# A change to a kernel

A Trainium2 kernel in raw Bass. Each change is traced through the code before it is run; then its result is given, and at the end why.

## The inputs

From the reference program:

~~~python
kernel_name = 'mk_flamingo_gated_d1_seqx_r8_3ce19a'
~~~

The reference program's inputs, by name, type and shape:

~~~text
x: float32 [64, 64, 128]
ctx_1024: float32 [64, 64, 128]
mask_Bx1xS2_if1: int32 [64, 1, 64]
g_xattn: float32 [1]
g_ffn: float32 [1]
L0_xattn_Wq: float32 [128, 128]
L0_xattn_bq: float32 [128]
L0_xattn_Wk: float32 [128, 128]
L0_xattn_bk: float32 [128]
L0_xattn_Wv: float32 [128, 128]
L0_xattn_bv: float32 [128]
L0_xattn_Wo: float32 [128, 128]
L0_xattn_bo: float32 [128]
L0_ffn_W1: float32 [8, 128, 512]
L0_ffn_b1: float32 [8, 512]
L0_ffn_W2: float32 [8, 512, 128]
L0_ffn_b2: float32 [8, 128]
L0_ffn_Wr: float32 [128, 8]
L0_ffn_br: float32 [8]
~~~

## The kernel

This version passes the check below. Parts that the changes do not touch are left out, as marked.

~~~python
import math
from contextlib import ExitStack
import numpy as np
import concourse.bass as bass
from concourse import mybir
F32 = mybir.dt.float32
F16 = mybir.dt.float16
I32 = mybir.dt.int32
ALU = mybir.AluOpType
ACT = mybir.ActivationFunctionType
AX = mybir.AxisListType
PE_ENGINE, SP_ENGINE = mybir.EngineType.PE, mybir.EngineType.SP
P = 128
B, S, D = 64, 64, 128
H, HD = 16, 8
T = B * S // P
NE, FF = 8, 512
FC = FF // P
NS = T + NE - 1
NA = 4
STK = 32
ROW_MASK = 25
MASKED = -60000.0
SCALE = 1.0 / math.sqrt(HD)
# ... lines 25 to 30 stand in the diff
ROW = 144
R_LOGIT, R_MEAN, R_VAR, R_STD, R_GATE, R_ID = 128, 136, 137, 138, 139, 140
CAP = 33 * P
SORTED = NE * CAP + P
GRP = 4
CHUNKS = ((0, 4), (4, 8), (8, 16), (16, 24), (24, 32))
GROUPS = ((0, 6), (6, 13), (13, 20), (20, 27), (27, 32))
EARLY = 2
SPLIT = GROUPS[EARLY][1]
N1 = math.ceil((SPLIT * P - NE * (P - 1)) / P)
# ... lines 41 to 47 stand in the diff
K_ID, K_TRI, K_ONE, K_EXP, K_SEL, K_BASE, NCH = 0, 128, 256, 384, 1408, 2432, 2440
def constants():
    f = np.zeros((P, NCF), np.float32)
    h = np.zeros((P, NCH), np.float16)
    r = np.arange(P)
    f[:, C_ID:C_ID + P] = np.eye(P)
    half = HD // 2
    div = np.exp(np.arange(half, dtype=np.float32) * np.float32(-(math.log(10000.0) / half)))
    ang = (np.arange(S, dtype=np.float32)[:, None] * div[None, :]).astype(np.float32)
    cos, sin = np.cos(ang.astype(np.float64)), np.sin(ang.astype(np.float64))
    c = np.repeat(cos, 2, axis=1)
    s = np.stack([-sin, sin], axis=-1).reshape(S, HD)
    f[:, C_COS:C_COS + HD] = np.tile(c, (P // S, 1))
    f[:, C_SIN:C_SIN + HD] = np.tile(s, (P // S, 1))
# ... lines 62 to 75 left out
        for hh in range(2):
# ... lines 77 to 80 left out
def wait(eng, sem, n):
    if n > 0:
        eng.wait_ge(sem, n)
def alone(eng, passed):
    eng.sem_inc(passed, 1)
def build(nc, x, ctx_t, mask, g_x, g_f, Wq, bq, Wk, bk, Wv, bv, Wo, bo, W1, W1r, W2, b2, Wr, br,
          x_t, WoN, const_f, const_h, const_i, rows, out):
    stack = ExitStack()
    with stack:
        def sb(name, shape, dt=F32):
            return stack.enter_context(nc.sbuf_tensor(name, shape, dt))
# ... lines 92 to 96 left out
        ident = cf[:, C_ID:C_ID + P]
        cos_t = cf[:, C_COS:C_COS + HD]
        sin_t = cf[:, C_SIN:C_SIN + HD]
        ident_h = ch[:, K_ID:K_ID + P]
# ... lines 101 to 105 left out
        pick = exp_h[:, 0, :]
# ... lines 107 to 112 left out
        id_wr = sb("id_wr", [P, QX])
        wo_t = sb("wo_t", [P, D])
        wo_n = sb("wo_n", [P, D])
        wo_x = sb("wo_x", [P, QX])
        bq_bc = sb("bq_bc", [P, D])
# ... lines 118 to 123 left out
        c_bc = sb("c_bc", [P, D])
        c_h = sb("c_h", [P, QX], F16)
        gates = sb("gates", [P, 2])
        tg = sb("tg", [P, 2])
        warm = sb("warm", [P, 2])
# ... lines 129 to 134 left out
        w1_h = sb("w1_h", [P, NE, FF], F16)
        w1_l = sb("w1_l", [P, NE, FF], F16)
# ... lines 137 to 139 left out
        b2_h = sb("b2_h", [P, D], F16)
        x_all = sb("x_all", [P, T, ROW])
        x_int = x_all[:, :, :].bitcast(I32)
# ... lines 143 to 147 left out
        rstd = sb("rstd", [P, T, 1])
        qk = sb("qk", [P, 2, 2 * D])
        rot = sb("rot", [P, 2, 2 * D])
        rot_s = sb("rot_s", [P, 2, 2 * D])
        WIN = 2 * H * STK + 8
        stk = sb("stk", [P, 2, WIN], F16)
# ... lines 154 to 160 stand in the diff
        rden = sb("rden", [P, 2, H])
        on = sb("on", [P, 2, D])
        onT = sb("onT", [P, 2, P])
        st6b = sb("st6b", [P, 2, 6])
# ... lines 165 to 174 left out
        oh = sb("oh", [P, T + len(GROUPS) + 1, NE], F16)
# ... lines 176 to 199 left out
        gT = sb("gT", [P, 2, 2, P], F16)
        hT = sb("hT", [P, 2, FC, P])
        fin = sb("fin", [P, FRING, D])
        ps = [stack.enter_context(nc.psum_tensor(f"ps{i}", [P, 1024], F32)) for i in range(4)]
        bank = [ps[i // 2][:, 512 * (i % 2):512 * (i % 2) + 512] for i in range(8)]
        ps_st = ps[0]
        ps_s = ps[1]
        ps_onT = bank[4][:, 0:P]
        ps_op = bank[4][:, P:P + QX]
# ... lines 209 to 215 stand in the diff
        ps_kv = bank[6][:, 2 * D:4 * D]
        ps_o = bank[7][:, 0:2 * P]
        s_wq, s_wkv, s_wr, s_const, s_cf, s_mk, s_qb, s_kb, s_vo, s_late, s_bld, s_ids = (sem(n) for n in (
            "wq_loaded", "wkv_loaded", "wr_loaded", "const16_loaded", "const32_loaded", "mask_loaded", "query_bias_loaded",
# ... lines 220 to 224 left out
        (s_avg, s_kz, s_z0, s_z1, s_bq, s_mn, s_mb, s_means, s_wc, s_ks, s_tg, s_prep, s_c, s_cs, s_bh, s_idc,
         s_blank, s_oh0, s_wow) = (sem(n) for n in (
# ... lines 227 to 230 left out
        s_vz, s_v1, s_kz2, s_cz = sem("value_buffers_zeroed"), sem("value_ones_made"), sem("kbd_second_half_zeroed"), sem("output_bias_zeroed")
        s_wox, s_const2, s_idw, s_zb = sem("output_router_made"), sem("selectors_loaded"), sem("identity_copied"), sem("expert_biases_zeroed")
        kbd_ld = [sem(f"kbd_loaded{i}") for i in range(RING)]
        (bn_s, bn_a, rv1, rs1, qkv_done, qe_ev, lx_ev, k_ev, v_ev, rope1, rope2, rope_done, hi_done, lo_done, mrow,
         stk_done, kT_ev, qT_ev, s_done, mx_done, mxT_done, mxT_ev, st_done, p_rdy, pv_done, rden_done,
         on_done, onT_done, onT_ev, op_done, x2_done, bn2_s, bn2_a) = (sem(n) for n in (
# ... lines 237 to 241 left out
        (g_var, g_std, g_step, g_dif, g_exp, g_oh, g_sum, g_rank, g_dest, g_gate, g_end, g_endi, g_off, g_te, g_read) = (
            sem(n) for n in (
                "route_var_eps", "route_rstd", "route_step", "route_differences", "route_exp", "route_onehot",
                "route_counted", "route_ranks", "route_places", "route_gates", "route_ends", "route_ends_copied",
                "tile_offsets", "tile_experts", "route_ranks_read"))
# ... lines 247 to 250 left out
        f_z, f_T, f_hi, f_lo, f_h, f_gelu, f_y, f_fin = (sem(n) for n in (
# ... lines 252 to 272 left out
        def live(t):
            return 0 <= t < T
        def tile(u):
            return 0 <= u < NS
        def t_bank(u):
            return 6 if u < 4 else 6 + u % 2
# ... lines 279 to 284 left out
        def out_step(u):
            return F0 + 5 + u // 2 if u < 3 else min(max(SCATTER_AT) - 2 + u, STEPS - 1)
        def used(which, u):
            return max((v + 1 for v in range(u) if which(v) == which(u)), default=0)
        def sum_at(g):
# ... lines 290 to 299 stand in the diff
        def _(sp):
            sp.dma_start(wq_t[:, :], Wq).then_inc(s_wq, 16)
            sp.dma_start(wr_n[:, :], Wr).then_inc(s_wr, 16)
            a, b = CHUNKS[0]
            sp.dma_start(x_all[:, a:b, 0:D], x_d[:, a:b, :]).then_inc(s_x[0], 16)
# ... lines 305 to 309 left out
            sp.dma_start(bq_bc[:, :], vec(bq).partition_broadcast(P)).then_inc(s_qb, 16)
            sp.dma_start(ch[:, K_EXP + P:], const_h[:, K_EXP + P:]).then_inc(s_const2, 16)
            a, b = CHUNKS[1]
            sp.dma_start(x_all[:, a:b, 0:D], x_d[:, a:b, :]).then_inc(s_x[1], 16)
            sp.dma_start(wo_t[:, :], Wo).then_inc(s_vo, 16)
            sp.dma_start(wo_n[:, :], WoN).then_inc(s_vo, 16)
            sp.dma_start(bv_bc[:, :], vec(bv).partition_broadcast(P)).then_inc(s_vo, 16)
            sp.dma_start(bo_col[:, :], bo.rearrange("(p o) -> p o", o=1)).then_inc(s_vo, 16)
            sp.dma_start(gates[:, 0:1], vec(g_x).partition_broadcast(P)).then_inc(s_late, 16)
            sp.dma_start(gates[:, 1:2], vec(g_f).partition_broadcast(P)).then_inc(s_late, 16)
            sp.dma_start(br_bc[:, :], vec(br).partition_broadcast(P)).then_inc(s_late, 16)
            a, b = CHUNKS[2]
            sp.dma_start(x_all[:, a:b, 0:D], x_d[:, a:b, :]).then_inc(s_x[2], 16)
            def rows_of(c):
                a, b = CHUNKS[c]
                sp.dma_start(x_all[:, a:b, 0:D], x_d[:, a:b, :]).then_inc(s_x[c], 16)
# ... lines 326 to 331 left out
            def step(i):
                t = i - 1
                if live(t):
                    s, par = t % RING, t % 2
# ... lines 336 to 340 left out
                    wait(sp, st_done, t - RING + 1)
                    alone(sp, sp_passed)
                    for g in range(4):
                        r = slice(STK * g, STK * g + STK)
                        sp.dma_start(kbd[r, s, g // 2, :, g % 2, :],
                                     kT[r, par, :, :].rearrange("p a (b k) -> p (a b) k", b=2)).then_inc(kbd_ld[s], 16)
# ... lines 347 to 358 left out
                        sp.dma_start(b2_f[r:r + NE, :], b2).then_inc(s_bld, 16)
                if i in EXPERT_AT:
                    e = EXPERT_AT[i]
                    wait(sp, s_w1lo, e - 1)
# ... lines 363 to 368 stand in the diff
                wait(sp, f_fin, t - GOT + 1)
                alone(sp, sp_passed)
                if t >= GOT:
                    u = t - GOT
# ... lines 373 to 375 left out
            def offsets(t, b):
                return nc.values_load_multi_w_load_instructions(
                    off_i[0:1, t:min(t + 8, b)], engines=[SP_ENGINE], min_val=0, max_val=SORTED - P,
                    skip_runtime_bounds_check_because="a tile starts in the region of its expert or on the last blank rows")[1]
# ... lines 380 to 387 left out
            sp.wait_ge(g_sent[0], 16 * SPLIT)
# ... lines 389 to 401 left out
            sp.wait_ge(g_sent[1], 16 * (T - SPLIT))
# ... lines 403 to 407 left out
        def _(pool):
            pool.memset(avg[:, :], 1.0 / P).then_inc(s_avg, 1)
            pool.memset(vx[:, :, :, :, :], 0.0).then_inc(s_vz, 1)
            pool.memset(kbd[:, 0:2, :, :, :, :], 0.0).then_inc(s_kz, 1)
            pool.wait_ge(s_cf, 16)
            def rstd_of(c):
                ts = slice(c * GRP, (c + 1) * GRP)
                pool.wait_ge(rv1, c + 1)
                pool.tensor_tensor(rstd[:, ts, :], rvar[:, ts, :],
                                   cf[:, C_POW:C_POW + 1].rearrange("p (o n) -> p o n", o=1).broadcast_to([P, GRP, 1]),
                                   ALU.pow).then_inc(rs1, 1)
# ... lines 419 to 437 left out
            def step(i):
                t = i - 1
                if live(t):
                    par = t % 2
                    pool.wait_ge(hi_done, 2 * t + 2)
                    wait(pool, stk_done, t - 1)
                    f = rot[:, par, :].rearrange("p (h d) -> p h d", d=HD)
                    win = heads(stk[:, par, :], 0, 2 * H)
                    pool.tensor_tensor(win[:, :, 16:24], f, win[:, :, 8:16], ALU.subtract).then_inc(lo_done, 1)
# ... lines 447 to 449 left out
                if live(t):
                    par = t % 2
                    pool.wait_ge(qe_ev, t + 1)
                    pool.wait_ge(k_ev, t + 1)
                    wait(pool, hi_done, 2 * t - 2)
                    wait(pool, lo_done, t - 1)
# ... lines 456 to 458 left out
                    pool.tensor_tensor(rot[:, par, :].rearrange("p (h d) -> p h d", d=HD), f, over_h(cos_t, 2 * H),
                                       ALU.mult).then_inc(rope1, 1)
                    pool.tensor_tensor(rot_s[:, par, :].rearrange("p (h c two) -> p h c two", c=HD // 2, two=2),
                                       qk[:, par, :].rearrange("p (h c two) -> p h c two", c=HD // 2, two=2)[:, :, :, ::-1],
                                       sin_p, ALU.mult).then_inc(rope2, 1)
                    pool.wait_ge(rope2, t + 1)
                    pool.tensor_tensor(rot[:, par, :], rot[:, par, :], rot_s[:, par, :], ALU.add).then_inc(rope_done, 1)
# ... lines 466 to 469 left out
                if i == 4:
# ... lines 471 to 473 left out
                    pool.memset(x_all[:, :, R_ID:ROW], 0.0).then_inc(s_idc, 1)
                for u in range(NS):
# ... lines 476 to 479 left out
                    pool.indirect_dma_start(
                        out=out_d, out_offset=bass.IndirectOffsetOnAxis(ap=got_i[:, u % GOT, R_ID:R_ID + 1], axis=0),
                        in_=fin[:, u % FRING, :], in_offset=None,
                        bounds_check=B * S - 1, oob_is_err=False).then_inc(f_st[pair(u) % (FRING // 2)], 16)
# ... lines 484 to 487 left out
        def _(act):
# ... lines 489 to 492 left out
            act.dma_start(cf[:, :], const_f).then_inc(s_cf, 16)
            act.dma_start(ch[:, 0:K_EXP + P], const_h[:, 0:K_EXP + P]).then_inc(s_const, 16)
            a, b = CHUNKS[1]
            act.dma_start(xt_all[:, a:b, :], xt_d[:, a:b, :]).then_inc(s_xt[1], 16)
# ... lines 497 to 516 stand in the diff
                    wait(act, f_h, u - 1)
# ... lines 518 to 524 stand in the diff
                        act.wait_ge(s_mb, 2)
                    wait(act, rope2, t - 1)
                    act.activation(qk[:, par, D:2 * D], ps_kv[:, 0:D], ACT.Identity, scale=mask_s[:, t:t + 1]).then_inc(k_ev, 1)
                    if t == 0:
                        act.wait_ge(s_z1, 5)
# ... lines 530 to 536 stand in the diff
                if live(t):
                    act.wait_ge(stk_done, t + 1)
                    if t >= 2:
                        act.wait_ge(kbd_ld[(t - 2) % RING], ((t - 2) // RING + 1) * 64)
                    act.activation(kT[:, t % 2, :, :].rearrange("p a n -> p (a n)"), ps_stk[:, NA * P:2 * NA * P], ACT.Copy
                                   ).then_inc(kT_ev, 1)
# ... lines 543 to 560 stand in the diff
                    act.activation(onT[:, t % 2, :], ps_onT, ACT.Copy).then_inc(onT_ev, 1)
                if i - 2 in EXPERT_AT:
                    e = EXPERT_AT[i - 2]
                    act.wait_ge(s_w1c, e + 1)
                    act.activation(w1_h[:, e, :], w1_f[:, e % 2, :], ACT.Copy, scale=W_SCALE).then_inc(s_w1hi, 1)
                if i - 2 in GROUP_AT:
                    g = GROUP_AT[i - 2]
                    a, b = GROUPS[g]
                    act.wait_ge(g_dif, g + 1)
                    act.activation(lexp[:, a:b, :], ldif[:, a:b, :], ACT.Exp).then_inc(g_exp, 1)
                u = i - F0 - 1
                if tile(u):
                    act.wait_ge(f_h, u + 1)
                    wait(act, f_y, u - 1)
                    act.activation(hT[:, u % 2, :, :].rearrange("p c n -> p (c n)"), bank[2 + u % 2], ACT.Gelu,
                                   scale=1.0 / W_SCALE).then_inc(f_gelu, 1)
            pipeline(step)
        @block.tensor
        def _(pe):
# ... lines 580 to 582 left out
            pe.matmul(bank[0][:, 0:D], avg[:, :], wq_t[:, :], start=True, stop=True)
            pe.matmul(bank[0][:, D:QX], avg[:, :], wr_n[:, :], start=True, stop=True).then_inc(s_means, 1)
            def rank_of(g):
                a, b = GROUPS[g]
                n = b - a
                pe.wait_ge(g_oh, g + 1)
                pe.wait_ge(g_sum, g + 1)
                wait(pe, g_read, g)
                o = ps_rank[:, 0:n * NE].rearrange("p (t e) -> p t e", e=NE)
                pe.matmul(o, tri_h, oh[:, oh_at(g), :], start=True, stop=False)
                for m in range(n - 1):
                    k = n - 1 - m
                    pe.matmul(o[:, m + 1:n, :], ones_h,
                              oh[:, sum_at(g) + 1 + m:sum_at(g) + 2 + m, :].broadcast_to([P, k, NE]), start=False, stop=False)
                mm = pe.matmul(o, ones_h, oh[:, sum_at(g):sum_at(g) + 1, :].broadcast_to([P, n, NE]), start=False, stop=True)
                if g in (EARLY, len(GROUPS) - 1):
                    mm = pe.matmul(ps_end, ones_h, oh[:, sum_at(g + 1), :], start=True, stop=True)
                mm.then_inc(g_rank, 1)
# ... lines 601 to 610 left out
            def rows_transposed(u):
                if u == 0:
                    pe.wait_ge(s_w1lo, NE)
                    pe.wait_ge(s_w2ld, 16 * NE)
                    pe.wait_ge(s_bh, 3)
                    pe.wait_ge(v_ev, 4 * T)
                if u == 5:
                    pe.wait_ge(on_done, T)
                pe.wait_ge(f_z, u + 1)
                if u < 6:
                    wait(pe, f_lo, used(t_bank, u))
                pe.transpose(bank[t_bank(u)][:, 0:P], z[:, u % 2, :], ident).then_inc(f_T, 1)
            def first_layer(u):
                e, par = experts[u], u % 2
                if u == 0:
                    pe.wait_ge(mx_done, T)
                pe.wait_ge(f_lo, u + 1)
                for c in range(FC):
                    o = bank[2 + par][:, P * c:P * c + P]
                    w_h = w1_h[:, bass.ds(e, 1), P * c:P * c + P].rearrange("p o n -> p (o n)")
                    w_l = w1_l[:, bass.ds(e, 1), P * c:P * c + P].rearrange("p o n -> p (o n)")
                    pe.matmul(o, w_h, gT[:, par, 0, :], start=True, stop=False)
                    pe.matmul(o, w_h, gT[:, par, 1, :], start=False, stop=False)
                    mm = pe.matmul(o, w_l, gT[:, par, 0, :], start=False, stop=True)
# ... lines 635 to 642 stand in the diff
                if u < 6 or u == NS - 1:
                    wait(pe, f_fin, used(y_bank, u))
                o = bank[y_bank(u)][:, 0:D]
                one = exp_h[:, bass.ds(e, 1), :].rearrange("p o n -> p (o n)")
                pe.matmul(o, one, b2_h[:, :], start=True, stop=False)
                for c in range(FC):
                    mm = pe.matmul(o, hT[:, par, c, :], w2_f[:, bass.ds(e, 1), c, :].rearrange("p o n -> p (o n)"),
                                   start=False, stop=(c == FC - 1))
                mm.then_inc(f_y, 1)
            def step(i):
                t = i
                if live(t):
                    par = t % 2
# ... lines 656 to 662 left out
                        pe.wait_ge(s_xt[c], 32)
                    wait(pe, v_ev, 4 * t)
                    wait(pe, lx_ev, t)
# ... lines 666 to 678 stand in the diff
                        for a in range(NA):
# ... lines 680 to 724 stand in the diff
                    if t == 0:
                        pe.wait_ge(s_const2, 16)
                    pe.wait_ge(mxT_ev, t + 1)
                    wait(pe, p_rdy, t)
                    for j in range(8):
                        pe.matmul(ps_st[:, P * j:P * j + P], sel_h[:, j, :], mxT[:, par, :], start=True, stop=False)
                        for b in range(2):
                            c = P * j + S * b
                            mm = pe.matmul(ps_st[:, c:c + S],
# ... lines 734 to 765 stand in the diff
            dve.memset(bk_f[:, :], 0.0).then_inc(s_z0, 1)
            dve.memset(bk_h[:, :], 0.0).then_inc(s_z1, 1)
            dve.memset(stk[:, :, :], 0.0).then_inc(s_z1, 1)
            dve.wait_ge(s_z1, 2)
            for par in range(2):
                dve.memset(q_stack(par)[:, :, ROW_MASK:ROW_MASK + 1], 1.0).then_inc(s_z1, 1)
            dve.memset(mx[:, :, :], 0.0).then_inc(s_z1, 1)
            dve.memset(kbd[:, 2:RING, :, :, :, :], 0.0).then_inc(s_kz2, 1)
            dve.wait_ge(s_z1, 5)
            def stats_of(t):
                if t == CHUNKS[chunk_of(t)][0]:
                    dve.wait_ge(s_x[chunk_of(t)], 16)
                dve.bn_stats(st6[:, t % 2, :], x_all[:, t, 0:D]).then_inc(bn_s, 1)
                dve.wait_ge(bn_s, t + 1)
                dve.bn_aggr(mv[:, t, :], st6[:, t % 2, :]).then_inc(bn_a, 1)
                if t % GRP == GRP - 1:
                    dve.wait_ge(bn_a, t + 1)
                    ts = slice(t + 1 - GRP, t + 1)
                    dve.tensor_scalar(rvar[:, ts, :], mv[:, ts, 1:2], EPS, None, ALU.add).then_inc(rv1, 1)
# ... lines 785 to 787 left out
            for hh in range(2):
                dve.memset(vx[64 * hh:64 * hh + 64, :, :, :, 16 * hh + HD:16 * hh + HD + 1], 1.0).then_inc(s_v1, 1)
            dve.wait_ge(s_means, 1)
            dve.tensor_tensor(wqx[:, 0:D], wq_t[:, :], bank[0][:, 0:D], ALU.subtract).then_inc(s_wc, 1)
            dve.tensor_tensor(wqx[:, D:QX], wr_n[:, :], bank[0][:, D:QX], ALU.subtract).then_inc(s_wc, 1)
            dve.tensor_tensor(id_wr[:, P:QX], wr_n[:, :], bank[0][:, D:QX], ALU.subtract).then_inc(s_wc, 1)
            dve.wait_ge(s_kb, 32)
            up, low = slice(0, 64), slice(32, 64)
            dve.tensor_scalar(bk_h[up, :], bk_f[up, :], W_SCALE, None, ALU.mult).then_inc(s_bq, 1)
            dve.wait_ge(s_bq, 1)
            dve.scalar_tensor_tensor(out=bk_h[low, :], in0=bk_f[low, :], scalar=W_SCALE, in1=bk_h[low, :],
                                     op0=ALU.mult, op1=ALU.subtract).then_inc(s_bq, 1)
# ... lines 800 to 804 left out
            dve.tensor_scalar(mask_b[:, :], mask_f[:, :], 1.0, -MASKED, ALU.subtract, ALU.mult).then_inc(s_mb, 1)
            dve.tensor_scalar(mask_s[:, :], mask_f[:, :], 1.0 / W_SCALE, None, ALU.mult).then_inc(s_mb, 1)
            def output_bias():
                dve.wait_ge(s_cf, 16)
                dve.wait_ge(s_vo, 64)
                dve.tensor_copy(id_wr[:, 0:P], ident).then_inc(s_idw, 1)
                dve.tensor_tensor(c_tmp[:, :], wo_n[:, :], bv_bc[:, :], ALU.mult).then_inc(s_prep, 1)
                dve.wait_ge(s_prep, 1)
                dve.tensor_reduce(c_col[:, 0:1], c_tmp[:, :], AX.X, ALU.add).then_inc(s_prep, 1)
                dve.wait_ge(s_prep, 2)
                dve.tensor_scalar(c_col[:, 1:2], c_col[:, 0:1], bo_col[:, :], None, ALU.add).then_inc(s_prep, 1)
                dve.wait_ge(s_prep, 3)
                dve.wait_ge(s_tg, 1)
                dve.tensor_scalar(c_col[:, 2:3], c_col[:, 1:2], tg[:, 0:1], None, ALU.mult).then_inc(s_prep, 1)
                dve.wait_ge(s_prep, 4)
# ... lines 820 to 832 stand in the diff
                dve.wait_ge(s_bh, 1)
                lo = slice(32, 32 + NE)
                dve.tensor_tensor(b2_h[lo, :], b2_f[lo, :], b2_h[lo, :], ALU.subtract).then_inc(s_bh, 1)
# ... lines 836 to 845 left out
            def group(g):
                a, b = GROUPS[g]
                return slice(a, b), b - a
            def route_var(g):
                ts, n = group(g)
                dve.wait_ge(bn2_a, GROUPS[g][1])
                dve.tensor_scalar(rvar2[:, ts, :], x_all[:, ts, R_VAR:R_VAR + 1], EPS, None, ALU.add).then_inc(g_var, 1)
            def route_scaled(g):
                ts, n = group(g)
                dve.wait_ge(g_std, g + 1)
                dve.tensor_tensor(logit[:, ts, :], x_all[:, ts, R_LOGIT:R_LOGIT + NE],
                                  x_all[:, ts, R_STD:R_STD + 1].broadcast_to([P, n, NE]), ALU.mult).then_inc(r_logit, 1)
            def route_logits(g):
# ... lines 859 to 863 left out
                dve.tensor_tensor(logit[:, ts, :], logit[:, ts, :], over_t(br_bc[:, :], n), ALU.add).then_inc(r_logit, 1)
            def route_max(g):
                ts, n = group(g)
                dve.wait_ge(r_logit, 3 * g + 2)
                dve.tensor_reduce(lmax[:, ts], logit[:, ts, :], AX.X, ALU.max).then_inc(r_logit, 1)
            def route_dif(g):
                ts, n = group(g)
                dve.wait_ge(r_logit, 3 * g + 3)
                dve.tensor_tensor(ldif[:, ts, :], logit[:, ts, :], over_e(lmax[:, ts], n), ALU.subtract).then_inc(g_dif, 1)
# ... lines 873 to 878 left out
            def route_first(g):
                ts, n = group(g)
                dve.wait_ge(r_first, 2 * g + 1)
                dve.tensor_reduce(cmax[:, ts], cand[:, ts, :], AX.X, ALU.max).then_inc(r_first, 1)
# ... lines 883 to 886 left out
            def route_count(g):
                dve.wait_ge(g_oh, g + 1)
                wait(dve, g_sum, g)
                with nc.allow_low_precision(reason="whole numbers up to 33 * 8 + 32"):
                    dve.tensor_reduce(oh[:, sum_at(g + 1), :], oh[:, sum_at(g):sum_at(g + 1), :].rearrange("p t e -> p e t"),
                                      AX.X, ALU.add).then_inc(g_sum, 1)
            def route_place(g):
                ts, n = group(g)
                dve.wait_ge(g_rank, g + 1)
                if g in (EARLY, len(GROUPS) - 1):
                    k = int(g > EARLY)
                    dve.tensor_copy(end_f[:, k, :], ps_end).then_inc(g_end, 1)
                    if k == 1:
                        dve.tensor_copy(end_i[:, :], ps_end).then_inc(g_endi, 1)
                dve.tensor_tensor(place[:, ts, :], ps_rank[:, 0:n * NE].rearrange("p (t e) -> p t e", e=NE),
                                  oh[:, oh_at(g), :], ALU.mult).then_inc(g_read, 1)
# ... lines 903 to 953 left out
            def tile_offsets(k):
                n, ts, tc = table_span(k)
                then(dve.tensor_reduce(off_f[:, 0, ts], off_c[:, ts, :], AX.X, ALU.add))
                if k == 0:
                    dve.scalar_tensor_tensor(out=off_i[:, ts], in0=cf[0:1, C_IOTA:C_IOTA + n], scalar=float(P),
                                             in1=off_f[:, 0, ts], op0=ALU.mult, op1=ALU.add).then_inc(g_off, 1)
# ... lines 960 to 962 left out
            def tile_experts(k):
# ... lines 964 to 969 left out
                with nc.allow_low_precision(reason="whole numbers below 8 ** 8"):
                    dve.tensor_reduce(te_w[:, wa:wb], te_q[:, wa:wb, :, :].rearrange("p w j e -> p w (j e)"), AX.X, ALU.add
                                      ).then_inc(g_te, 1)
            def tiles_begun():
                then(dve.tensor_scalar(started[:, 0:NE], base[:, 0, 1, 4:4 + NE], float(N1), None, ALU.min))
                then(dve.tensor_tensor(done[:, :], started[:, 1:NE + 1], started[:, 0:NE], ALU.subtract))
                dve.tensor_scalar(room[:, :], done[:, 1:NE], float(P), float(CAP), ALU.mult, ALU.add)
                then(dve.tensor_scalar(first[:, N1:NS], cf[0:1, C_IOTA:C_IOTA + N2], done[0:1, 0:1], float(P), ALU.add, ALU.mult))
            def step(i):
                before, after, third = (GROUP_AT.get(i - n) for n in (1, 2, 3))
                u = i - F0
                if tile(u):
                    s = u % GOT
                    dve.wait_ge(f_got[pair(u) % (GOT // 2)], pair_count(u, GOT // 2))
                    wait(dve, f_T, u - 1)
                    dve.tensor_scalar(z[:, u % 2, 0:D - 1], got[:, s, 0:D - 1], got[:, s, R_MEAN:R_MEAN + 1],
                                      got[:, s, R_STD:R_STD + 1], ALU.subtract, ALU.mult).then_inc(f_z, 1)
                u = i - F0 - 1
                if tile(u):
                    dve.wait_ge(f_hi, u + 1)
# ... lines 990 to 996 stand in the diff
                    o_ps = ps_o.rearrange("p (h c) -> p h c", c=16)
                    dve.reciprocal(rden[:, t % 2, :], o_ps[:, :, HD]).then_inc(rden_done, 1)
                    dve.wait_ge(rden_done, t + 1)
                    wait(dve, onT_done, t - 1)
# ... lines 1001 to 1015 stand in the diff
                    dve.tensor_tensor(w1_f[:, e % 2, :], w1_f[:, e % 2, :], w1_r[:, e % 2, :], ALU.subtract).then_inc(s_w1c, 1)
                if i - 3 in EXPERT_AT:
                    e = EXPERT_AT[i - 3]
# ... lines 1019 to 1039 stand in the diff
                    route_cand(after)
                if third is not None:
                    route_sum(third)
                    route_dest(third)
                for t in STATS_AT.get(i, ()):
                    stats_of(t)
                if before is not None:
                    route_logits(before)
                if after is not None:
                    route_first(after)
                if third is not None:
                    route_recip(third)
                if before is not None:
                    route_max(before)
                if after is not None:
                    route_onehot(after)
                if third is not None:
                    route_gates(third)
                if before is not None:
# ... lines 1059 to 1070 stand in the diff
                    dve.wait_ge(rope_done, t + 1)
                    wait(dve, stk_done, t - 1)
                    win = heads(stk[:, par, :], 0, 2 * H)
                    f = rot[:, par, :].rearrange("p (h d) -> p h d", d=HD)
                    q_f, k_f = (f[:, w * H:w * H + H, :].rearrange("p h (o d) -> p h o d", o=1).broadcast_to([P, H, 2, HD])
                                for w in range(2))
# ... lines 1077 to 1087 stand in the diff
                if i == 8:
                    dve.wait_ge(s_ids, 16)
                    dve.wait_ge(s_idc, 1)
                    dve.tensor_copy(x_int[:, :, R_ID], ids[:, :]).then_inc(s_idc, 1)
# ... lines 1092 to 1096 left out
                if i == F0 - 4:
                    tile_counts(0)
                    tile_starts(0)
                if i == F0 - 3:
# ... lines 1101 to 1103 left out
                if i == F0 - 2:
                    tiles_begun()
                last = max(GROUP_AT) + 3
# ... lines 1107 to 1117 left out
                if tile(u):
# ... lines 1119 to 1123 left out
                    dve.scalar_tensor_tensor(out=fin[:, s, :], in0=bank[y_bank(u)][:, 0:D],
                                             scalar=got[:, u % GOT, R_GATE:R_GATE + 1], in1=got[:, u % GOT, 0:D],
                                             op0=ALU.mult, op1=ALU.add).then_inc(f_fin, 1)
# ... lines 1127 to 1154 left out
~~~

## The check

Each version is built for the chip and then run in the instruction-level simulator with its race detector on. The run must end, and the outputs must be finite and agree with the reference within bounds. A version can fail by a data race, a semaphore race, a deadlock, NaN or inf, wrong values, a read of memory that it has not written, or a refusal by the build. The simulator fills memory that was never written with NaN and refuses most reads of bytes that still belong to an earlier tile.

## Change 1, to the kernel above

~~~diff
--- before.py
+++ after.py
@@ -25,6 +25,7 @@
 EPS = 1e-5
 OUT_OF_RANGE = 8192
 RING = 4
+VRING = 5
 GOT = 20
 W_SCALE = 64.0
 QX = D + NE
@@ -41,7 +42,7 @@
 N2 = NS - N1
 PACK = 8
 W1N, W2N = math.ceil(N1 / PACK), math.ceil(N2 / PACK)
-F0 = SPLIT + 14
+F0 = SPLIT + 13
 STEPS = F0 + NS + 3
 FRING = 20
 C_ID, C_COS, C_SIN, C_IOTA, C_REV, C_POW, C_EPS, C_OCT, NCF = 0, 128, 136, 144, 184, 192, 193, 194, 202
@@ -154,7 +155,7 @@
         kT = sb("kT", [P, 2, NA, P], F16)
         qT = sb("qT", [P, RING, NA, P], F16)
         kbd = sb("kbd", [P, RING, 2, 2 * NA, 2, S], F16)
-        vx = sb("vx", [P, RING, 2, 8, 32])
+        vx = sb("vx", [P, VRING, 2, 8, 32])
         mx = sb("mx", [P, 2, P], F16)
         mxT = sb("mxT", [P, 2, P], F16)
         pr = sb("pr", [P, 2, 8, 2, S])
@@ -209,7 +210,7 @@
         ps_rank = bank[4][:, 272:272 + 8 * NE]
         ps_end = bank[4][:, 344:344 + NE]
         ps_stk = bank[5].bitcast(F16)
-        ps_mx = bank[5].bitcast(F16)[:, 0:P]
+        ps_mx = bank[4].bitcast(F16)[:, 2 * 352:2 * 352 + P]
         ps_q = bank[6][:, 0:D]
         ps_lx = bank[6][:, D:QX]
         ps_qx = bank[6][:, 0:QX]
@@ -290,10 +291,10 @@
             return (GROUPS[g][0] if g < len(GROUPS) else T) + g
         def oh_at(g):
             return slice(sum_at(g) + 1, sum_at(g + 1))
-        GROUP_AT = {b - 1 + 6: g for g, (a, b) in enumerate(GROUPS)}
+        GROUP_AT = {b - 1 + 5: g for g, (a, b) in enumerate(GROUPS)}
         STATS_AT = {i: (4 + 2 * i, 5 + 2 * i) if i < 4 else (i + 8,) for i in range(T - 8)}
         RSTD_AT = {1: 1, 3: 2, 7: 3, 11: 4, 15: 5, 19: 6, 23: 7}
-        SCATTER_AT = {**{i: 1 for i in (*range(15, 21), *range(22, 32))}, 32: 4, 36: 3, 37: 2, 38: 2, 41: 3, 42: 2}
+        SCATTER_AT = {**{i: 1 for i in (*range(14, 20), *range(21, 30))}, 30: 2, 31: 2, 32: 1, 35: 3, 36: 2, 37: 2, 40: 3, 41: 2}
         EXPERT_AT = {4 + 3 * e: e for e in range(NE)}
         block = stack.enter_context(nc.Block())
         @block.sync
@@ -363,6 +364,8 @@
                     alone(sp, sp_passed)
                     sp.dma_start(w1_f[:, e % 2, :], W1[e, :, :]).then_inc(s_w1ld[e % 2], 16)
                     sp.dma_start(w1_r[:, e % 2, :], W1r[e, :, :]).then_inc(s_w1ld[e % 2], 16)
+                if i - 1 in EXPERT_AT:
+                    e = EXPERT_AT[i - 1]
                     sp.dma_start(w2_f[:, e, :, :], W2[e, :, :].rearrange("(c p) d -> p c d", p=P)).then_inc(s_w2ld, 16)
             pipeline(step)
             def row_tile(t, slot, offset):
@@ -497,20 +500,12 @@
             act.dma_start(ct_all[:, a:b, :], ct_d[:, a:b, :]).then_inc(s_xt[1], 16)
             act.wait_ge(s_wkv, 32)
             act.activation(wkv[:, 0:D], wk_t[:, :], ACT.Copy, scale=W_SCALE).then_inc(s_ks, 1)
+            def values(t, b):
+                v_ps = ps_kv[:, D:2 * D].rearrange("p (j hh d) -> p j hh d", hh=2, d=HD)
+                for hh in range(2):
+                    act.activation(vx[64 * hh:64 * hh + 64, t % VRING, b, :, 16 * hh:16 * hh + HD],
+                                   v_ps[64 * b:64 * b + 64, :, hh, :], ACT.Copy).then_inc(v_ev, 1)
             def step(i):
-                t = i - 4
-                if live(t):
-                    act.wait_ge(st_done, t + 1)
-                    wait(act, pv_done, t - 1)
-                    act.activation(pr[:, t % 2, :, :, :].rearrange("p j b q -> p (j b q)"), ps_st[:, :], ACT.Exp,
-                                   scale=SCALE).then_inc(p_rdy, 1)
-                if t == T - 1:
-                    act.activation(warm[:, :], gates[:, :], ACT.Gelu)
-                t = i - 3
-                if live(t):
-                    act.wait_ge(mxT_done, t + 1)
-                    wait(act, st_done, t - 1)
-                    act.activation(mxT[:, t % 2, :], ps_mx, ACT.Copy).then_inc(mxT_ev, 1)
                 u = i - F0
                 if tile(u):
                     act.wait_ge(f_T, u + 1)
@@ -518,7 +513,7 @@
                     act.activation(gT[:, u % 2, 0, :], bank[t_bank(u)][:, 0:P], ACT.Copy).then_inc(f_hi, 1)
                 t = i
                 if live(t):
-                    par, s = t % 2, t % RING
+                    par = t % 2
                     act.wait_ge(qe_ev, t + 1)
                     act.activation(x_all[:, t, R_LOGIT:R_LOGIT + NE], ps_lx, ACT.Copy).then_inc(lx_ev, 1)
                     if t == 0:
@@ -530,7 +525,19 @@
                     wait(act, stk_done, t - 1)
                     act.activation(k_stack(par)[:, :, ROW_MASK], mask_b[:, t:t + 1].broadcast_to([P, H]), ACT.Copy
                                    ).then_inc(mrow, 1)
-                if i == 3:
+                    wait(act, pv_done, t - VRING + 1)
+                    if t == 0:
+                        act.wait_ge(s_v1, 2)
+                    values(t, 0)
+                t = i - 3
+                if live(t):
+                    act.wait_ge(mxT_done, t + 1)
+                    wait(act, st_done, t - 1)
+                    act.activation(mxT[:, t % 2, :], ps_mx, ACT.Copy).then_inc(mxT_ev, 1)
+                t = i
+                if live(t):
+                    values(t, 1)
+                if i == 1:
                     act.wait_ge(s_late, 48)
                     act.activation(tg[:, :], gates[:, :], ACT.Tanh).then_inc(s_tg, 1)
                 t = i - 1
@@ -543,18 +550,15 @@
                     wait(act, st_done, t - RING + 1)
                     act.activation(qT[:, t % RING, :, :].rearrange("p a n -> p (a n)"), ps_stk[:, 0:NA * P], ACT.Copy
                                    ).then_inc(qT_ev, 1)
-                t = i
-                if live(t):
-                    s = t % RING
-                    wait(act, pv_done, t - RING + 1)
-                    if t == 0:
-                        act.wait_ge(s_v1, 2)
-                    v_ps = ps_kv[:, D:2 * D].rearrange("p (j hh d) -> p j hh d", hh=2, d=HD)
-                    for b in range(2):
-                        for hh in range(2):
-                            act.activation(vx[64 * hh:64 * hh + 64, s, b, :, 16 * hh:16 * hh + HD],
-                                           v_ps[64 * b:64 * b + 64, :, hh, :], ACT.Copy).then_inc(v_ev, 1)
-                t = i - 5
+                t = i - 3
+                if live(t):
+                    act.wait_ge(st_done, t + 1)
+                    wait(act, pv_done, t - 1)
+                    act.activation(pr[:, t % 2, :, :, :].rearrange("p j b q -> p (j b q)"), ps_st[:, :], ACT.Exp,
+                                   scale=SCALE).then_inc(p_rdy, 1)
+                if t == T - 1:
+                    act.activation(warm[:, :], gates[:, :], ACT.Gelu)
+                t = i - 4
                 if live(t):
                     act.wait_ge(onT_done, t + 1)
                     wait(act, op_done, t - 1)
@@ -635,8 +639,6 @@
                 mm.then_inc(f_h, 1)
             def second_layer(u):
                 e, par = experts.pop(u), u % 2
-                if u == 0:
-                    pe.wait_ge(mxT_ev, T)
                 if u == 5:
                     pe.wait_ge(p_rdy, T)
                 pe.wait_ge(f_gelu, u + 1)
@@ -666,13 +668,45 @@
                     pe.matmul(ps_qx, xt_all[:, t, :], wqx[:, :], start=True, stop=True)
                     pe.matmul(ps_kv, ct_all[:, t, :], wkv[:, :], start=True, stop=False)
                     pe.matmul(ps_kv[:, 0:D], pick, bk_h[:, :], start=False, stop=True).then_inc(qkv_done, 1)
+                t = i - 5
+                if live(t):
+                    pe.wait_ge(onT_ev, t + 1)
+                if i - 3 in GROUP_AT:
+                    if not live(t):
+                        pe.wait_ge(x2_done, T)
+                    rank_of(GROUP_AT[i - 3])
+                if live(t):
+                    if t == 0:
+                        pe.wait_ge(s_cs, 2)
+                    pe.matmul(ps_op, pick, c_h[:, :], start=True, stop=False)
+                    pe.matmul(ps_op, onT[:, t % 2, :], wo_x[:, :], start=False, stop=True).then_inc(op_done, 1)
+                t = i - 4
+                if live(t):
+                    s, par = t % VRING, t % 2
+                    pe.wait_ge(p_rdy, t + 1)
+                    pe.wait_ge(v_ev, t * 4 + 4)
+                    if t == 0:
+                        pe.wait_ge(s_cs, 2)
+                    wait(pe, on_done, t)
+                    for j in range(8):
+                        for b in range(2):
+                            mm = pe.matmul(ps_o[S * b:S * b + S, 32 * j:32 * j + 32], pr[:, par, j, b, :], vx[:, s, b, j, :],
+                                           start=True, stop=True)
+                    mm.then_inc(pv_done, 1)
+                if live(i - 5):
+                    pe.wait_ge(x2_done, i - 4)
+                if i - 3 in GROUP_AT:
+                    pe.wait_ge(g_read, GROUP_AT[i - 3] + 1)
+                t = i - 3
+                if live(t):
+                    pe.wait_ge(mx_done, t + 1)
+                    pe.transpose(ps_mx, mx[:, t % 2, :], ident_h).then_inc(mxT_done, 1)
                 t = i - 1
                 if live(t):
                     par = t % 2
                     pe.wait_ge(hi_done, 2 * t + 2)
                     pe.wait_ge(lo_done, t + 1)
                     pe.wait_ge(mrow, t + 1)
-                    wait(pe, mxT_ev, t - 1)
                     wait(pe, qT_ev, t)
                     for w in range(2):
                         first = w * (H * STK + 8)
@@ -680,45 +714,6 @@
                             c = (w * NA + a) * P
                             mm = pe.transpose(ps_stk[:, c:c + P], stk[:, par, first + a * P:first + a * P + P], ident_h)
                     mm.then_inc(stk_done, 1)
-                t = i - 4
-                if live(t):
-                    s, par = t % RING, t % 2
-                    pe.wait_ge(p_rdy, t + 1)
-                    pe.wait_ge(v_ev, t * 4 + 4)
-                    wait(pe, on_done, t)
-                    for j in range(8):
-                        for b in range(2):
-                            mm = pe.matmul(ps_o[S * b:S * b + S, 32 * j:32 * j + 32], pr[:, par, j, b, :], vx[:, s, b, j, :],
-                                           start=True, stop=True)
-                    mm.then_inc(pv_done, 1)
-                if tile(i - F0):
-                    rows_transposed(i - F0)
-                if tile(i - F0 - 1):
-                    first_layer(i - F0 - 1)
-                t = i - 2
-                if live(t):
-                    s = t % RING
-                    pe.wait_ge(kbd_ld[s], (t // RING) * 64 + 64)
-                    pe.wait_ge(qT_ev, t + 1)
-                    wait(pe, mx_done, t)
-                    for a in range(NA):
-                        for b in range(2):
-                            mm = pe.matmul(ps_s[S * b:S * b + S, 2 * P * a:2 * P * a + 2 * P], qT[:, s, a, S * b:S * b + S],
-                                           kbd[:, s, :, 2 * a + b, :, :].rearrange("p w h k -> p w (h k)"),
-                                           start=True, stop=True)
-                    mm.then_inc(s_done, 1)
-                t = i - 5
-                if live(t):
-                    if t == 0:
-                        pe.wait_ge(s_cs, 2)
-                    pe.wait_ge(on_done, t + 1)
-                    wait(pe, x2_done, t)
-                    if i - 3 in GROUP_AT:
-                        pe.wait_ge(g_read, GROUP_AT[i - 3] + 1)
-                    pe.transpose(ps_onT, on[:, t % 2, :], ident).then_inc(onT_done, 1)
-                if i == 3:
-                    pe.wait_ge(s_vo, 64)
-                    pe.matmul(bank[4][:, 0:NE], wo_n[:, :], id_wr[:, P:QX], start=True, stop=True).then_inc(s_wox, 1)
                 t = i - 3
                 if live(t):
                     s, par = t % RING, t % 2
@@ -734,32 +729,38 @@
                                            kbd[:, s, j % 2, 2 * (j // 2) + b, :, :].rearrange("p h k -> p (h k)"),
                                            qT[:, s, j // 2, S * b:S * b + S], start=False, stop=(b == 1))
                     mm.then_inc(st_done, 1)
-                if i - 2 in GROUP_AT:
-                    if live(i - 5):
-                        pe.wait_ge(onT_ev, i - 4)
-                    else:
-                        pe.wait_ge(x2_done, T)
-                    rank_of(GROUP_AT[i - 2])
-                t = i - 5
-                if live(t):
-                    pe.wait_ge(onT_ev, t + 1)
-                    pe.matmul(ps_op, pick, c_h[:, :], start=True, stop=False)
-                    pe.matmul(ps_op, onT[:, t % 2, :], wo_x[:, :], start=False, stop=True).then_inc(op_done, 1)
+                t = i - 4
+                if live(t):
+                    pe.wait_ge(on_done, t + 1)
+                    pe.transpose(ps_onT, on[:, t % 2, :], ident).then_inc(onT_done, 1)
+                t = i - 2
+                if live(t):
+                    s = t % RING
+                    pe.wait_ge(kbd_ld[s], (t // RING) * 64 + 64)
+                    pe.wait_ge(qT_ev, t + 1)
+                    wait(pe, mx_done, t)
+                    for a in range(NA):
+                        for b in range(2):
+                            mm = pe.matmul(ps_s[S * b:S * b + S, 2 * P * a:2 * P * a + 2 * P], qT[:, s, a, S * b:S * b + S],
+                                           kbd[:, s, :, 2 * a + b, :, :].rearrange("p w h k -> p w (h k)"),
+                                           start=True, stop=True)
+                    mm.then_inc(s_done, 1)
+                if i == 1:
+                    pe.wait_ge(s_vo, 64)
+                    pe.matmul(bank[7][:, 0:NE], wo_n[:, :], id_wr[:, P:QX], start=True, stop=True).then_inc(s_wox, 1)
+                if i == 2:
+                    pe.wait_ge(s_prep, 5)
+                    pe.wait_ge(s_wow, 2)
+                    pe.wait_ge(s_idw, 1)
+                    pe.matmul(bank[7][:, P:P + QX], c_bc[:, :], id_wr[:, :], start=True, stop=True).then_inc(s_c, 1)
+                if tile(i - F0):
+                    rows_transposed(i - F0)
+                if tile(i - F0 - 1):
+                    first_layer(i - F0 - 1)
                 if tile(i - F0):
                     expert_numbers(i - F0)
                 if tile(i - F0 - 2):
                     second_layer(i - F0 - 2)
-                t = i - 2
-                if live(t):
-                    pe.wait_ge(mx_done, t + 1)
-                    pe.wait_ge(qT_ev, min(T, t + 2))
-                    wait(pe, mxT_ev, t)
-                    pe.transpose(ps_mx, mx[:, t % 2, :], ident_h).then_inc(mxT_done, 1)
-                if i == 4:
-                    pe.wait_ge(s_prep, 5)
-                    pe.wait_ge(s_wow, 2)
-                    pe.wait_ge(s_idw, 1)
-                    pe.matmul(bank[4][:, P:P + QX], c_bc[:, :], id_wr[:, :], start=True, stop=True).then_inc(s_c, 1)
             pipeline(step)
         @block.vector
         def _(dve):
@@ -820,13 +821,13 @@
                 dve.tensor_scalar(c_bc[:, :], ones_h, c_col[:, 2:3], None, ALU.mult).then_inc(s_prep, 1)
                 dve.tensor_scalar(wo_x[:, 0:D], wo_t[:, :], tg[:, 0:1], None, ALU.mult).then_inc(s_wow, 1)
                 dve.wait_ge(s_wox, 1)
-                dve.tensor_scalar(wo_x[:, D:QX], bank[4][:, 0:NE], tg[:, 0:1], None, ALU.mult).then_inc(s_wow, 1)
+                dve.tensor_scalar(wo_x[:, D:QX], bank[7][:, 0:NE], tg[:, 0:1], None, ALU.mult).then_inc(s_wow, 1)
             def output_bias_halves():
                 dve.wait_ge(s_c, 1)
                 dve.wait_ge(s_cz, 1)
-                dve.tensor_copy(c_h[up, :], bank[4][up, P:P + QX]).then_inc(s_cs, 1)
+                dve.tensor_copy(c_h[up, :], bank[7][up, P:P + QX]).then_inc(s_cs, 1)
                 dve.wait_ge(s_cs, 1)
-                dve.tensor_tensor(c_h[low, :], bank[4][low, P:P + QX], c_h[low, :], ALU.subtract).then_inc(s_cs, 1)
+                dve.tensor_tensor(c_h[low, :], bank[7][low, P:P + QX], c_h[low, :], ALU.subtract).then_inc(s_cs, 1)
             def expert_biases():
                 dve.wait_ge(s_bld, 32)
                 dve.tensor_copy(b2_h[:, :], b2_f[:, :]).then_inc(s_bh, 1)
@@ -990,7 +991,30 @@
                     wait(dve, f_h, u - 1)
                     dve.tensor_tensor(gT[:, u % 2, 1, :], bank[t_bank(u)][:, 0:P], gT[:, u % 2, 0, :], ALU.subtract
                                       ).then_inc(f_lo, 1)
+                t = i
+                if live(t):
+                    if t == 0:
+                        dve.wait_ge(s_qb, 16)
+                    dve.wait_ge(rs1, t // GRP + 1)
+                    dve.wait_ge(qkv_done, t + 1)
+                    wait(dve, rope2, t - 1)
+                    dve.scalar_tensor_tensor(out=qk[:, t % 2, 0:D], in0=ps_q, scalar=rstd[:, t, :], in1=bq_bc[:, :],
+                                             op0=ALU.mult, op1=ALU.add).then_inc(qe_ev, 1)
                 t = i - 5
+                if live(t):
+                    dve.wait_ge(op_done, t + 1)
+                    dve.tensor_tensor(x_all[:, t, 0:QX], ps_op, x_all[:, t, 0:QX], ALU.add).then_inc(x2_done, 1)
+                if third is not None:
+                    route_place(third)
+                t = i - 5
+                if live(t):
+                    dve.wait_ge(x2_done, t + 1)
+                    dve.bn_stats(st6b[:, t % 2, :], x_all[:, t, 0:D]).then_inc(bn2_s, 1)
+                    dve.wait_ge(bn2_s, t + 1)
+                    dve.bn_aggr(x_all[:, t, R_MEAN:R_MEAN + 2], st6b[:, t % 2, :]).then_inc(bn2_a, 1)
+                if i in GROUP_AT:
+                    route_var(GROUP_AT[i])
+                t = i - 4
                 if live(t):
                     dve.wait_ge(pv_done, t + 1)
                     wait(dve, on_done, t - 1)
@@ -1001,15 +1025,6 @@
                     dve.tensor_tensor(on[:, t % 2, :].rearrange("p (h d) -> p h d", d=HD), o_ps[:, :, 0:HD],
                                       rden[:, t % 2, :].rearrange("p (h o) -> p h o", o=1).broadcast_to([P, H, HD]),
                                       ALU.mult).then_inc(on_done, 1)
-                t = i
-                if live(t):
-                    if t == 0:
-                        dve.wait_ge(s_qb, 16)
-                    dve.wait_ge(rs1, t // GRP + 1)
-                    dve.wait_ge(qkv_done, t + 1)
-                    wait(dve, rope2, t - 1)
-                    dve.scalar_tensor_tensor(out=qk[:, t % 2, 0:D], in0=ps_q, scalar=rstd[:, t, :], in1=bq_bc[:, :],
-                                             op0=ALU.mult, op1=ALU.add).then_inc(qe_ev, 1)
                 if i - 2 in EXPERT_AT:
                     e = EXPERT_AT[i - 2]
                     dve.wait_ge(s_w1ld[e % 2], 32 * (e // 2 + 1))
@@ -1019,21 +1034,6 @@
                     dve.wait_ge(s_w1hi, e + 1)
                     dve.scalar_tensor_tensor(out=w1_l[:, e, :], in0=w1_f[:, e % 2, :], scalar=W_SCALE,
                                              in1=w1_h[:, e, :], op0=ALU.mult, op1=ALU.subtract).then_inc(s_w1lo, 1)
-                t = i - 6
-                if live(t):
-                    dve.wait_ge(op_done, t + 1)
-                    dve.wait_ge(lx_ev, t + 1)
-                    dve.tensor_tensor(x_all[:, t, 0:QX], ps_op, x_all[:, t, 0:QX], ALU.add).then_inc(x2_done, 1)
-                if third is not None:
-                    route_place(third)
-                t = i - 6
-                if live(t):
-                    dve.wait_ge(x2_done, t + 1)
-                    dve.bn_stats(st6b[:, t % 2, :], x_all[:, t, 0:D]).then_inc(bn2_s, 1)
-                    dve.wait_ge(bn2_s, t + 1)
-                    dve.bn_aggr(x_all[:, t, R_MEAN:R_MEAN + 2], st6b[:, t % 2, :]).then_inc(bn2_a, 1)
-                if i in GROUP_AT:
-                    route_var(GROUP_AT[i])
                 if before is not None:
                     route_scaled(before)
                 if after is not None:
@@ -1059,12 +1059,6 @@
                     route_dif(before)
                 if after is not None:
                     route_count(after)
-                t = i - 2
-                if live(t):
-                    dve.wait_ge(s_done, t + 1)
-                    wait(dve, mxT_done, t - 1)
-                    dve.tensor_reduce(mx[:, t % 2, 0:H], ps_s[:, :].rearrange("p (h k) -> p h k", k=S), AX.X, ALU.max
-                                      ).then_inc(mx_done, 1)
                 t = i
                 if live(t):
                     par = t % 2
@@ -1077,11 +1071,17 @@
                     dve.tensor_copy(win[:, 0:H, 0:16].rearrange("p h (c d) -> p h c d", c=2), q_f).then_inc(hi_done, 1)
                     dve.tensor_copy(win[:, H:2 * H, :].rearrange("p h (c d) -> p h c d", c=4)[:, :, 1:4:2, :], k_f
                                     ).then_inc(hi_done, 1)
-                if i == 3:
+                t = i - 2
+                if live(t):
+                    dve.wait_ge(s_done, t + 1)
+                    wait(dve, mxT_done, t - 1)
+                    dve.tensor_reduce(mx[:, t % 2, 0:H], ps_s[:, :].rearrange("p (h k) -> p h k", k=S), AX.X, ALU.max
+                                      ).then_inc(mx_done, 1)
+                if i == 1:
                     dve.memset(c_h[:, :], 0.0).then_inc(s_cz, 1)
                     dve.memset(b2_f[:, :], 0.0).then_inc(s_zb, 1)
                     output_bias()
-                if i == 4:
+                if i == 2:
                     output_bias_halves()
                 if i == 20:
                     expert_biases()
~~~

### Trace

1. Hunks in order.
- VRING = 5 is added; `F0 = SPLIT + 13` (was 14); `vx` gets VRING slots.
- `ps_mx` moves from bank 5 to bank 4 (f16 columns 704 to 831, fp32 columns 352 to 415).
- GROUP_AT keys come one step earlier, and SCATTER_AT is redrawn.
- SP: the `w2_f` load moves one step later.
- ACT: Exp (was t = i-4) and the `mxT` copy (t = i-3) leave the top of the step. `values(t, b)` is split around `mxT`, Exp follows `qT` with t = i-3, `onT` has t = i-4, and `tg` runs at i == 1.
- PE: the step is reordered. Output projection and rank come early, then PV, mx transpose, stack transposes, score-transposed, `onT`, scores, set-up matmuls in bank 7, and last the expert work. `pe.wait_ge(mxT_ev, T)`, `wait(pe, mxT_ev, t - 1)` and `wait(pe, mxT_ev, t)` go.
- DVE: query evacuation first, x2 at i-5 without `lx_ev`, `on` at i-4, `mx` after the hi copies, and the bias work at i == 1 and 2 from bank 7.

2. Constants. T = 64*64/128 = 32. GROUPS[2][1] = 20, so SPLIT = 20 and F0 = 33. NS = 39. `live(t)` holds for 0 to 31.

3. `vx`. Growth is 2*8*32*4 = 2048 bytes per partition; the total cannot be formed. The Pool memset covers all slots with `vx[:, :, :, :, :]`, and so does the ones memset. Is slot reuse ordered? `wait(act, pv_done, t - VRING + 1)`: at t = 5 it needs pv_done 1, and PV of t = 0 was slot 0's reader. At t = 31 it needs 27, so PV of t = 26 is done. PE issues PV of t = 26 at step 30. Closed.

4. Bank 4 now holds onT, op, rank, end and mx. Could a PE write meet a reader? Per step the PE order is: op (t = i-5) after `pe.wait_ge(onT_ev, t + 1)`; then `pe.wait_ge(x2_done, i - 4)`; then the mx transpose; then `mxT_ev, t + 1` in the score-transposed part; then the onT transpose. At i = 10: onT of 5 is read before op of 5; x2 of 5 is done before mx of 7; mxT of 7 is read before onT of 6. In the middle of the loop each reader is waited for before the next writer of the bank.

5. The rank matmuls share bank 4 with op. Can DVE's `route_place` read while op is written? At i = 13 (group 0), DVE runs x2 with `dve.wait_ge(op_done, t + 1)` ahead of `route_place(third)`, and PE waits for `g_read` before mx. Each accumulation group is issued without another start inside it: rank finishes before `ps_op` starts. Closed.

6. The removed `lx_ev` wait before x2. ACT's `lx_ev` write to `x_all` for t precedes the onT copy for t on ACT, whose queue is strict FIFO by the Trainium skill's PSUM page; `onT_ev` gates op, and op gates x2. Closed through `onT_ev`.

7. Set-up in bank 7. At i == 1 PE waits for `s_vo` and writes columns 0:NE; DVE reads them after `s_wox`. At i == 2 PE waits for `s_wow` 2, so that read is over. DVE's c_h reads end with s_cs 2, and PV at t = 0 has `pe.wait_ge(s_cs, 2)`. ACT's `tg` at i == 1 feeds DVE's `s_tg` wait in the same step, and nothing that ACT waits for before `tg` stands behind that wait on DVE. Closed.

8. Steady-state order across engines, i = 10. PE issues qkv(10); DVE evacuates q(10); PE op(5) needs onT(5), made by ACT in step 9. PV(6) needs Exp(6) from ACT step 9. mx(7) needs DVE's reduce from step 9. Score-transposed(7) needs ACT's mxT(7), which in ACT's step 10 follows only the lx, k, mask and `values(10, 0)` instructions. None of those needs a later PE instruction of step 10. ACT's kT(9) needs stk(9), which PE issues before score-transposed. No cycle appears here.

9. Scatter counts. Keys 14 to 19 and 21 to 29 give 15; with 2, 2 and 1 that makes 20 = SPLIT. The late keys give 3+2+2+3+2 = 12 = T - SPLIT. Group 0 (6 tiles) is placed at step 13, before step 14. These agree. The Pool lines that consume them are partly left out.

10. First expert step, i = 33, where i - F0 = 0 and attention is not finished: t = i-3 = 30 is live. Does ACT's order still fit PE's? ACT step 33 begins with `u = i - F0`, `if tile(u):`, `act.wait_ge(f_T, u + 1)`, so it stops until f_T >= 1. Only after the gT copy does it reach `t = i - 3` and the mxT copy, which increments `mxT_ev` to 31.

11. Where does f_T come from? From `pe.transpose(...).then_inc(f_T, 1)` in `rows_transposed(u)`, called by `if tile(i - F0): rows_transposed(i - F0)`. In the new PE step this call stands after score-transposed, onT, scores and the set-up matmuls.

12. What precedes it in PE step 33? The mx transpose for t = 30, then score-transposed for t = 30, with `pe.wait_ge(mxT_ev, t + 1)`, that is mxT_ev >= 31. ACT has given one increment per step from t = 0 at step 3, so after step 32 the count is 30 (t = 0 to 29). The 31st is ACT's copy in step 33.

13. So PE waits for mxT_ev 31, which lies behind ACT's wait for f_T 1; and f_T 1 lies behind PE's wait for mxT_ev 31. Could another instruction raise either one? No printed line increments `mxT_ev` or `f_T` elsewhere, and `rows_transposed` has no other printed call.

14. Could `pipeline(step)` interleave steps so that the copy comes first? Its body is left out. Within one `step(33)` call, however, ACT's wait and copy are in one function body in that order, and likewise PE's. Whatever the step order, these two bodies wait on each other.

15. Old order for comparison. ACT formerly did the mxT copy before `act.wait_ge(f_T, u + 1)`, and PE formerly called `rows_transposed` before the score-transposed part; the old pair had no such cycle. The change moved both halves while F0 fell to 33, so t = 30 and 31 are both still in flight at steps 33 and 34.

16. Remaining places: the DVE and SP changes at i = 33 do not release either wait. DVE's z for u = 0 needs only gathered rows, and f_z then satisfies the wait inside `rows_transposed`, which PE never reaches.

17. Weighing. No race or bad read was found in steps before 33. The cycle at step 33 between `f_T` and `mxT_ev` holds on every schedule, as the waits sit in fixed program order on PE and ACT. The forecast is that the run hangs once the expert phase starts.

Verdict before the run: it deadlocks (chance of passing: 3 in 100).

### Result

The version deadlocked.

~~~text
DeadlockException: Deadlock detected!
simulate(): machine quiescent with 6 timeline(s) still parked — deadlock:
  Core 0: PE waits for ACT, ACT waits for PE.
  Core 0: PE is stuck at I-5184 (EventSemaphore, just before kernel.py:725): max_copied (Sem180) is 30 and must be >= 31. ACT I-2406 (Activation, kernel.py:536) would add 1, but comes 2 instructions after I-2403, where ACT is stuck; 1 more instruction would add to it.
  Core 0: ACT is stuck at I-2403 (Activation, kernel.py:513): ffn_transposed (Sem217) is 0 and must be >= 1. PE I-5227 (Matmult, kernel.py:626) would add 1, but comes 37 instructions after I-5184, where PE is stuck; 38 more instructions would add to it.
  Core 0: SP is stuck at I-494 (EventSemaphore, just before kernel.py:397): route_ends_copied (Sem203) is 0 and must be >= 1. DVE I-9664 (TensorCopy, kernel.py:901) would add 1, but comes 59 instructions after I-9562, where DVE is stuck.
  Core 0: DVE is stuck at I-9562 (EventSemaphore, just before kernel.py:1078): scores_made (Sem177) is 31 and must be >= 32. PE I-5221 (Matmult, kernel.py:744) would add 1, but comes 34 instructions after I-5184, where PE is stuck.
  Core 0: PL is stuck at I-1329 (EventSemaphore, just before kernel.py:436): route_places (Sem200) is 3 and must be >= 4. DVE I-9585 (TensorReduce, kernel.py:908) would add 1, but comes 13 instructions after I-9562, where DVE is stuck; 1 more instruction would add to it.
~~~

## Trying a fix

Steps 10 to 13 found it. At step 33 PE stops at max_copied 30, needing 31 (t = 30), and ACT stops at ffn_transposed 0, needing 1 (u = 0). ACT's `mxT` copy must come before its `f_T` wait again; SP, DVE and Pool trail behind.

~~~diff
--- before.py
+++ after.py
@@ -507,9 +507,4 @@
                                    v_ps[64 * b:64 * b + 64, :, hh, :], ACT.Copy).then_inc(v_ev, 1)
             def step(i):
-                u = i - F0
-                if tile(u):
-                    act.wait_ge(f_T, u + 1)
-                    wait(act, f_h, u - 1)
-                    act.activation(gT[:, u % 2, 0, :], bank[t_bank(u)][:, 0:P], ACT.Copy).then_inc(f_hi, 1)
                 t = i
                 if live(t):
@@ -535,4 +530,9 @@
                     wait(act, st_done, t - 1)
                     act.activation(mxT[:, t % 2, :], ps_mx, ACT.Copy).then_inc(mxT_ev, 1)
+                u = i - F0
+                if tile(u):
+                    act.wait_ge(f_T, u + 1)
+                    wait(act, f_h, u - 1)
+                    act.activation(gT[:, u % 2, 0, :], bank[t_bank(u)][:, 0:P], ACT.Copy).then_inc(f_hi, 1)
                 t = i
                 if live(t):
~~~

ACT now copies `mxT` for t = 30 and 31 at steps 33 and 34 before waiting for `f_T`, so PE reaches `rows_transposed`. DVE needs `f_hi` 1 only in step 34, after ACT's step 33. Exp stays behind the `gT` copy, but PE wants its result one step later. No count or space changes. The remaining risk is a fault after step 33 that the deadlock hid, in the left-out bank choice or table code. Chance of passing: 86 in 100.

The patched version passed the check.

The pass confirms that ACT's order was one half of the cycle, that mending this half is enough, and that nothing behind it fails the check; the patched version was not run on a chip. The patch cures the cycle and adds no wait. It gives up the `gT` copy's place at the head of ACT's step: at steps 33 and 34 the `mxT` copy now goes first. Calling `rows_transposed` before PE's score-transposed part is another place to mend, which no run tested.

## Why change 1 failed

The deciding rule comes from the code and the message: each engine meets its waits in program order, so an increment that stands below a wait cannot help to release it. Before the change, both halves were the other way round, and either one alone was enough to keep the cycle open.

A chip would hang too: the Trainium skill's page on debugging hangs names an unsatisfiable set of semaphore waits as a cause. Not run there.

The trace in hindsight. The forecast was right. Steps 10 to 13 decided it, and they hold.

Step 14 rested on the left-out body of `pipeline`; the message settles that doubt, since I-2406 comes after I-2403 and I-5227 after I-5184. Step 13's claim of no hidden increment is settled likewise: the message lists only later providers, 1 more and 38 more, which fit T = 32 and NS = 39.

Step 9 left open the Pool lines that use the scatter counts. The failing run did not reach their end; the patched version ran to its end with the same counts and passed.

To carry over. When a software-pipelined step is reordered on one engine or more, take the first step where a new phase overlaps the old one and list each engine's waits and increments in program order; a wait on each side standing ahead of the increment the other needs is a deadlock.
